# A change to a kernel

A Trainium2 kernel in Tile. Each change is traced through the code before it is run; then its result is given, and at the end why.

## The inputs

From the reference program:

~~~python
kernel_name = 'mk_gnn_resnorm_d2_gnn_r8_f751b6'
~~~

The reference program's inputs, by name, type and shape:

~~~text
x: float32 [6250, 128]
src: int32 [200000]
dst: int32 [200000]
edge_attr_128: float32 [200000, 128]
L0_gnn_Wq: float32 [8, 128, 16]
L0_gnn_Wk: float32 [8, 128, 16]
L0_gnn_Wv: float32 [8, 128, 16]
L0_gnn_Wke: float32 [8, 128, 16]
L0_gnn_Wve: float32 [8, 128, 16]
L0_gnn_gq: float32 [8, 16]
L0_gnn_bq: float32 [8, 16]
L0_gnn_gk: float32 [8, 16]
L0_gnn_bk: float32 [8, 16]
L0_gnn_gv: float32 [8, 16]
L0_gnn_bv: float32 [8, 16]
L0_gnn_gke: float32 [8, 16]
L0_gnn_bke: float32 [8, 16]
L0_gnn_gve: float32 [8, 16]
L0_gnn_bve: float32 [8, 16]
L0_gnn_relk_W: float32 [32, 16]
L0_gnn_relk_b: float32 [16]
L0_gnn_relk_g: float32 [16]
L0_gnn_relk_beta: float32 [16]
L0_gnn_relv_W: float32 [32, 16]
L0_gnn_relv_b: float32 [16]
L0_gnn_relv_g: float32 [16]
L0_gnn_relv_beta: float32 [16]
L0_gnn_z_W: float32 [16, 16]
L0_gnn_z_b: float32 [16]
L0_gnn_z_g: float32 [16]
L0_gnn_z_beta: float32 [16]
L1_gnn_W1: float32 [128, 128]
L1_gnn_b1: float32 [128]
L1_gnn_W2: float32 [128, 128]
L1_gnn_b2: float32 [128]
L1_gnn_W3: float32 [128, 128]
L1_gnn_b3: float32 [128]
~~~

## The kernel

This version passes the check below. Parts that the changes do not touch are left out, as marked.

~~~python
from contextlib import ExitStack
import numpy as np
import concourse.bass as bass
import concourse.tile as tile
from concourse import mybir
from concourse.bass import ds
FT = mybir.dt.float32
BF = mybir.dt.bfloat16
F16 = mybir.dt.float16
I32 = mybir.dt.int32
AF = mybir.ActivationFunctionType
OP = mybir.AluOpType
AX = mybir.AxisListType
PSUM = bass.MemoryType.PSUM
DRAM = bass.MemoryType.DRAM
N, E, H = 6250, 200000, 8
NTL = 49
NP = NTL * 128
NR = 6400
G, T = 56, 28
GE = G and T * 128
EP = G * GE
# ... lines 23 to 27 left out
VEC = ["gq", "bq", "gk", "bk", "gv", "bv", "gke", "bke", "gve", "bve",
       "kg", "kb", "kbeta", "vb", "vg", "vbeta", "b1", "b2", "b3"]
VI = {n: i for i, n in enumerate(VEC)}
class Gnn:
    def __init__(self, ctx, tc, et, xt, x, srcg, dstg, dstr, dstj, dstf, ds0, dge, srcf, wt, vec, blk, rows, wl, cst, out):
        self.ctx, self.tc, self.nc = ctx, tc, tc.nc
        self.et, self.xt, self.x, self.srcg, self.dstg = et, xt, x, srcg, dstg
        self.dstr, self.dstj, self.dstf, self.srcf = dstr, dstj, dstf, srcf
        self.ds0, self.dge = ds0, dge
        self.wt, self.vec, self.blk, self.rows, self.wl, self.cst, self.out = wt, vec, blk, rows, wl, cst, out
        self.run()
    def mark(self, name):
        pass
    def dram(self, name, shape, dt):
        return self.dpool.tile(shape, dt, name=name)
    def run(self):
        ctx, tc, nc = self.ctx, self.tc, self.nc
        self.dpool = ctx.enter_context(tc.tile_pool(name="dram", bufs=1, space=DRAM))
        self.cp = ctx.enter_context(tc.tile_pool(name="cp", bufs=1))
        self.TAB = self.dram("TAB", [NP, 240], FT)
        self.Q3 = self.dram("Q3", [NR, 384], BF)
# ... lines 49 to 66 stand in the diff
        self.fast_l1()
    def slow(self):
        self.sp = self.fp
        self.slow_l0()
        self.slow_l1()
    def consts(self):
        nc, cp = self.nc, self.cp
        self.ident = cp.tile([128, 128], FT, name="ident")
        nc.sync.dma_start(self.ident, self.cst[:, 248:376])
        self.bm8 = cp.tile([128, 8], FT, name="bm8")
        nc.vector.tensor_reduce(self.bm8, self.ident.rearrange("p (h d) -> p h d", d=16), axis=AX.X, op=OP.add)
        self.vc = cp.tile([128, len(VEC)], FT, name="vc")
        nc.scalar.dma_start(self.vc, self.vec)
        self.ones = cp.tile([128, 128], FT, name="ones128")
        nc.gpsimd.memset(self.ones, 1.0)
        self.eps = cp.tile([128, 1], FT, name="eps")
        nc.vector.memset(self.eps, EPS)
        self.pidx_i = cp.tile([128, 1], I32, name="pidx_i")
# ... lines 85 to 87 left out
        ii = cp.tile([128, 128], I32, name="iota_i")
# ... lines 89 to 92 left out
        nc.vector.tensor_scalar(self.par, self.pidx, 64.0, float(NTL), op0=OP.is_ge, op1=OP.mult)
        self.iob = cp.tile([128, 128], BF, name="iob")
        nc.vector.tensor_copy(self.iob, ii)
        self.identb = cp.tile([128, 128], BF, name="identb")
        nc.vector.tensor_copy(self.identb, self.ident)
        nd = self.nd = cp.tile([128, NR // 128], I32, name="nd")
        nc.gpsimd.iota(nd, pattern=[[128, NR // 128]], base=0, channel_multiplier=1)
        nc.sync.dma_start(self.NID.rearrange("(i p) o -> p (i o)", p=128), nd[:, :NTL])
# ... lines 101 to 107 left out
    def weights(self):
# ... lines 109 to 111 left out
        self.nwu = cp.tile([128, 360], FT, name="nwu")
        self.nwt = cp.tile([128, 368], FT, name="nwt")
        self.nct = cp.tile([128, 368], FT, name="nct")
        self.zm = cp.tile([128, 128], FT, name="zm")
        self.zrows = cp.tile([128, 3, 128], FT, name="zrows")
        nc.sync.dma_start(self.zrows, bass.AP(tensor=self.rows.tensor, offset=0, ap=[[0, 128], [128, 3], [1, 128]]))
        self.w123 = cp.tile([128, 3, 128], FT, name="w123")
        nc.sync.dma_start(self.w123, self.wl)
        with tc.tile_pool(name="wp", bufs=1) as wp, tc.tile_pool(name="wps", bufs=6, space=PSUM) as ps:
# ... lines 121 to 125 left out
            WQ, WK, WV, WKE, WVE = range(5)
            hp = wp.tile([128, 248], FT, name="hbpm")
            nc.sync.dma_start(hp, self.cst[:, 0:248])
            HB, PM = hp[:, 0:120], hp[:, 120:248]
            def mm(lhsT, rhs, n, dst):
                p = ps.tile([128, 512], FT, name="wpp")
                nc.tensor.matmul(p[:lhsT.shape[1], :n], lhsT, rhs, start=True, stop=True)
                self.flip = not self.flip
                if self.flip:
                    nc.vector.tensor_copy(dst, p[:lhsT.shape[1], :n])
                else:
                    nc.scalar.copy(dst, p[:lhsT.shape[1], :n])
            def mmw(i, m, n, dst):
# ... lines 139 to 152 stand in the diff
                mm(PM, z[:, :120], 120, m[:, :120])
                mmw(wi, m[:, :120], 120, dst)
            mq = wp.tile([128, 128], FT, name="mq")
            nc.vector.tensor_scalar(mq[:, :120], HB, self.col("kg"), 0.25, op0=OP.mult, op1=OP.mult)
            nc.vector.tensor_scalar(mq[:, 120:128], self.bm8, self.col("kbeta"), 0.25, op0=OP.mult, op1=OP.mult)
            z = wp.tile([128, 128], FT, name="wz", bufs=3)
# ... lines 159 to 170 stand in the diff
            nc.vector.tensor_copy(self.nct, p[:, :368])
            zl = wp.tile([128, 128], FT, name="wzl")
            nc.vector.tensor_scalar(zl[:, :120], HB, self.col("vg"), None, op0=OP.mult)
            nc.vector.tensor_scalar(zl[:, 120:128], self.bm8, self.col("vbeta"), None, op0=OP.mult)
            mm(zl, blk[:, 4, :], 128, self.zm)
    def rsq(self, out, in_, tmp):
# ... lines 177 to 220 stand in the diff
        nc.scalar.copy(outs[0], src)
        nc.gpsimd.tensor_sub(t, src, outs[0])
        nc.scalar.copy(outs[1], t)
        nc.gpsimd.tensor_sub(outs[2], t, outs[1])
    def flags(self):
        tc, nc, cp = self.tc, self.nc, self.cp
        W = EP // 128
        with tc.tile_pool(name="gp", bufs=1) as wk, tc.tile_pool(name="gps", bufs=1, space=PSUM) as ps:
            dt = wk.tile([128, W + 63], I32, name="dt")
            nc.sync.dma_start(dt, bass.AP(tensor=self.dstf.tensor, offset=0, ap=[[W, 128], [1, W + 63]]))
# ... lines 231 to 236 stand in the diff
            nc.vector.scalar_tensor_tensor(jf, dt[:, 0:W], 0.0, dt[:, 1:W + 1], op0=OP.add, op1=OP.is_gt, accum_out=v[:, 0:1])
            L = E - 127 * W
            for k, (p, c0, c1) in enumerate(((128, 0, L), (127, L, W))):
                nc.vector.scalar_tensor_tensor(jf[:p, c0:c1], dt[:p, c0:c1], 0.0, dt[:p, c0 + 63:c1 + 63],
                                               op0=OP.add, op1=OP.is_equal, accum_out=v[:p, 1 + k:2 + k])
            dgf = wk.tile([128, 2, G], FT, name="dgf")
            nc.vector.tensor_copy(dgf, dge)
            sp = wk.tile([128, G], FT, name="sp")
            nc.vector.tensor_sub(sp, dgf[:, 1, :], dgf[:, 0, :])
            nc.vector.tensor_scalar(sp, sp, -127.0, None, op0=OP.add)
            nc.vector.tensor_reduce(v[:, 3:4], sp, axis=AX.X, op=OP.max)
            nc.vector.tensor_reduce(v[:, 4:5], v[:, 0:4], axis=AX.X, op=OP.max)
            pv = ps.tile([1, 128], FT, name="ipv")
            nc.tensor.transpose(pv, v[:, 4:5], self.ident)
            vm = wk.tile([1, 1], FT, name="vm")
            nc.vector.tensor_reduce(vm, pv, axis=AX.X, op=OP.max)
            nc.vector.tensor_scalar(vm, vm, 0.0, None, op0=OP.is_le)
            fl = cp.tile([1, 1], I32, name="fl")
            nc.vector.tensor_copy(fl, vm)
            bgf = wk.tile([128, G], FT, name="bgf")
            self.bgi = cp.tile([128, G], I32, name="bgi")
# ... lines 258 to 344 stand in the diff
            def load(h):
                g, hf = divmod(h, 2)
                eb = EB[h] = w1.tile([128, HT_ * 128], FT, name="eb", bufs=3)
                nc.sync.dma_start(eb, self.et[g, :, hf * HT_ * 128:(hf + 1) * HT_ * 128])
                if hf == 0:
                    si = SI[g] = w1.tile([128, T], I32, name="si", bufs=3)
                    nc.sync.dma_start(si, self.srcg[g * 128:(g + 1) * 128, :])
            def load_g(g):
                oh = OH[g] = w1.tile([128, GE], BF, name="ohT", bufs=3)
                nc.sync.dma_start(oh, bass.AP(tensor=self.DREL.tensor, offset=self.DREL.offset + g * GE, ap=[[0, 128], [1, GE]]))
# ... lines 355 to 358 left out
            def load_q(g):
                qw = QW[g] = wk.tile([128, 384], BF, name="qw")
                nc.sync.dma_start(qw, self.Q3[ds(first(g), 128), :])
            def load_od(g):
                od = ODW[g] = w1.tile([128, 2], FT, name="odw", bufs=3)
                nc.sync.dma_start(od, self.OD[ds(first(g), 128), :])
            def onehot(g, a):
                s = slice(a * GE // 2, (a + 1) * GE // 2)
                nc.vector.tensor_scalar(OH[g][:, s], OH[g][:, s], self.pidx, None, op0=OP.is_equal)
            def u_pair(h, b):
                eb = EB[h]
                part = 0 if b < 4 else 1
                if b in (0, 4):
                    SQ["u", h, part] = w1.tile([128, 8, 240], FT, name="squ", tag="sq", bufs=3)
                sq = SQ["u", h, part]
                o = 2 * b - PARTS[part][0]
                pu = ps.tile([128, 2, 240], FT, name="pu", bufs=2)
                for k in range(2):
                    j = 2 * b + k
                    nc.tensor.matmul(pu[:, k, :], eb[:, j * 128:(j + 1) * 128], self.ewu, start=True, stop=True)
                nc.scalar.activation(sq[:, o:o + 2, :], pu, AF.Square)
            def red(kind, h, part, R):
                t0, t1 = PARTS[part]
                n = t1 - t0
                sq = SQ.pop((kind, h, part))
                if part == 0:
                    R[h] = w1.tile([128, HT_, 16], FT, name="r" + kind, bufs=2 if kind == "u" else 5)
                v = wk.tile([128, 128], FT, name="v", bufs=4)
                nc.vector.tensor_reduce(v[:, :n * 16], sq[:, :n, :].rearrange("p t (h d) -> p (t h) d", d=15), axis=AX.X, op=OP.add)
                self.rsq(R[h][:, t0:t1, :].rearrange("p t h -> p (t h)"), v[:, :n * 16], v[:, :n * 16])
            def t_pair(h, b):
                g, hf = divmod(h, 2)
                eb = EB[h]
                if b == 0:
                    Y[h] = w1.tile([128, HT_, 240], FT, name="y", bufs=5)
                y = Y[h]
                pt = ps.tile([128, 2, 240], FT, name="pt", bufs=2)
                for k in range(2):
                    j = 2 * b + k
                    nc.tensor.matmul(pt[:, k, :], eb[:, j * 128:(j + 1) * 128], self.ewt, start=True, stop=True)
                nc.vector.tensor_mul(y[:, 2 * b:2 * b + 2, :].rearrange("p t (h d) -> p (t h) d", d=15),
                                     pt.rearrange("p t (h d) -> p (t h) d", d=15),
                                     R1[h][:, 2 * b:2 * b + 2, :].rearrange("p t h -> p (t h)").unsqueeze(2).to_broadcast([128, 32, 15]))
                for k in range(2):
                    j = 2 * b + k
                    nc.gpsimd.indirect_dma_start(
                        out=y[:, j, :], out_offset=None, in_=self.TAB[:, :],
                        in_offset=bass.IndirectOffsetOnAxis(ap=SI[g][:, hf * HT_ + j:hf * HT_ + j + 1], axis=0),
                        compute_op=OP.add)
            def y2(h, part, a, n):
                if a == PARTS[part][0]:
                    SQ["y", h, part] = w1.tile([128, 8, 240], FT, name="sqy", tag="sq", bufs=3)
                sq = SQ["y", h, part]
                o = a - PARTS[part][0]
                nc.scalar.activation(sq[:, o:o + n, :], Y[h][:, a:a + n, :], AF.Square)
            def q_quad(h, b):
                g, hf = divmod(h, 2)
                t0 = 4 * b
                n = min(4, HT_ - t0)
                part = b // 2
                if b % 2 == 0:
                    SQ["p", h, part] = w1.tile([128, 8, 120], FT, name="pr", bufs=2)
                    if b == 0:
                        SQ["c", h] = wk.tile([128, HT_, 8], FT, name="cc")
# ... lines 423 to 425 left out
                for k in range(n):
                    j = hf * HT_ + t0 + k
# ... lines 428 to 431 left out
                nc.scalar.copy(SQ["c", h][:, t0:t0 + n, :], pq[:, :n, 120:128])
            def q_red(h, part):
                t0, t1 = PARTS[part]
                pr = SQ.pop(("p", h, part))
                if part == 0:
                    SQ["s", h] = wk.tile([128, HT_, 8], FT, name="s")
                nc.vector.tensor_reduce(SQ["s", h][:, t0:t1, :], hd(pr[:, :t1 - t0, :]), axis=AX.X, op=OP.add)
            def logits(h):
                g, hf = divmod(h, 2)
                s, cc = SQ.pop(("s", h)), SQ.pop(("c", h))
                if hf == 0:
                    QK[g] = w1.tile([128, T, 8], FT, name="qk", bufs=4)
                nc.gpsimd.tensor_mul(s, s, R2[h][:, :, 0:8])
                nc.gpsimd.tensor_add(QK[g][:, hf * HT_:(hf + 1) * HT_, :], s, cc)
                nc.sync.dma_start(QF[h * GE // 2:(h + 1) * GE // 2, :].rearrange("(p j) h -> p (j h)", j=HT_),
                                  QK[g][:, hf * HT_:(hf + 1) * HT_, :].rearrange("p j h -> p (j h)"))
            def lse_a(g):
                od = ODW[g]
                oi = wk.tile([128, 1], I32, name="oi")
                nc.vector.tensor_scalar(oi, od[:, 0:1], float(GE * (g + 1)), None, op0=OP.min)
                run = wk.tile([128, 512], FT, name="run")
                nc.gpsimd.indirect_dma_start(out=run, out_offset=None, in_=QF[:, :],
                                             in_offset=bass.IndirectOffsetOnAxis(ap=oi, axis=0))
                mk = wk.tile([128, 64], FT, name="mk")
                nc.vector.tensor_scalar(mk, self.iota[:, :64], od[:, 1:2], -BIG, op0=OP.is_ge, op1=OP.mult)
                SQ["l", g] = (run, mk)
            def lse_b(g):
                run, mk = SQ.pop(("l", g))
                xm = wk.tile([128, 8, 64], FT, name="xm")
                nc.gpsimd.tensor_add(xm, run.rearrange("p (s h) -> p h s", h=8), mk.unsqueeze(1).to_broadcast([128, 8, 64]))
# ... lines 462 to 464 left out
                nc.vector.tensor_scalar(nm, mx, -1.0, None, op0=OP.mult)
                se = wk.tile([128, 8], FT, name="se")
                for h in range(8):
                    nc.scalar.activation(xm[:, h, :], xm[:, h, :], AF.Exp, bias=nm[:, h:h + 1], accum_out=se[:, h:h + 1])
                nc.scalar.activation(se, se, AF.Ln)
                SQ["se", g] = (se, mx)
            def lse_c(g):
                se, mx = SQ.pop(("se", g))
                nc.vector.tensor_add(se, se, mx)
                l3 = wk.tile([128, 3, 8], BF, name="l3")
# ... lines 475 to 480 left out
            def lse_x(g, hf):
# ... lines 482 to 484 left out
                for j in range(hf * HT_, (hf + 1) * HT_):
                    for m in range(3):
                        nc.tensor.matmul(pl[:, j, :], OH[g][:, j * 128:(j + 1) * 128], L3[g][:, m, :], start=(m == 0), stop=(m == 2))
            def v_m(h):
                g, hf = divmod(h, 2)
                t0 = hf * HT_
                pl = L3["p", g]
                m = M[h] = wk.tile([128, HT_, 128], FT, name="m")
                nc.vector.tensor_sub(m[:, :, 120:128], QK[g][:, t0:t0 + HT_, :], pl[:, t0:t0 + HT_, :])
                wv = wk.tile([128, HT_, 8], FT, name="wv")
                nc.gpsimd.tensor_mul(wv, m[:, :, 120:128], R2[h][:, :, 8:16])
                nc.vector.tensor_mul(hd(m[:, :, 0:120]), hd(Y[h][:, :, 120:240]), wv.unsqueeze(3).to_broadcast([128, HT_, 8, 15]))
            def v_tr(h, b):
                g, hf = divmod(h, 2)
                t0 = 4 * b
                n = min(4, HT_ - t0)
                pE = ps.tile([128, 4, 128], BF, name="pE")
                for k in range(n):
                    j = hf * HT_ + t0 + k
                    nc.tensor.transpose(pE[:, k, :], OH[g][:, j * 128:(j + 1) * 128], self.identb)
                ohE = wk.tile([128, 4, 128], FT, name="ohE", bufs=3)
                nc.scalar.copy(ohE[:, :n, :], pE[:, :n, :])
                M["e", h, b] = ohE
            def v_seg(h, b):
                g, hf = divmod(h, 2)
                t0 = 4 * b
                n = min(4, HT_ - t0)
                ohE = M.pop(("e", h, b))
                if hf == 0 and b == 0:
                    ACC[g] = ps.tile([128, 128], FT, name="acc")
                for k in range(n):
                    j = hf * HT_ + t0 + k
                    nc.tensor.matmul(ACC[g], ohE[:, k, :], M[h][:, t0 + k, :], start=(j == 0), stop=(j == T - 1))
            def v_out(g):
                ag = wk.tile([128, 128], FT, name="agw")
                nc.scalar.copy(ag, ACC.pop(g))
                nc.gpsimd.indirect_dma_start(out=self.AGG[:, :], in_=ag, in_offset=None, compute_op=OP.add,
                                             out_offset=bass.IndirectOffsetOnAxis(ap=self.bgi[:, g:g + 1], axis=0))
            odp = w1.tile([128, NB, 4], FT, name="odp")
            oi2 = w1.tile([128, NB, 2], I32, name="oip")
            nid2 = w1.tile([128, NB, 2], I32, name="nidp")
            sf = self.srcf.rearrange("(a b) -> a b", b=1)
            def slots_start():
                nc.gpsimd.memset(odp, 0.0)
                ov = self.OD.rearrange("(q two) o -> q (two o)", two=2)
                nc.sync.dma_start(odp[:, :NB - 1, :], ov[0:3072, :].rearrange("(k p) o -> p k o", p=128))
                nc.sync.dma_start(odp[:64, NB - 1, :], ov[3072:3136, :])
                nc.scalar.copy(oi2, odp[:, :, 0:4:2])
                nc.gpsimd.iota(nid2, pattern=[[256, NB], [1, 2]], base=0, channel_multiplier=2)
            def slots(k):
                sh = [128, 2, 64]
                sr = wk.tile(sh, I32, name="sr")
                for q in range(2):
                    nc.gpsimd.indirect_dma_start(out=sr[:, q, :], out_offset=None, in_=sf,
                                                 in_offset=bass.IndirectOffsetOnAxis(ap=oi2[:, k, q:q + 1], axis=0))
                t1 = wk.tile(sh, FT, name="sl1", bufs=1)
                ti = wk.tile(sh, I32, name="sl2", bufs=1)
                nc.vector.tensor_tensor(t1, self.iota[:, :64].unsqueeze(1).to_broadcast(sh),
                                        odp[:, k, 1:4:2].unsqueeze(2).to_broadcast(sh), op=OP.is_ge)
                nc.vector.scalar_tensor_tensor(ti, t1, 12800.0, sr, op0=OP.mult, op1=OP.max)
                nc.scalar.copy(ti[:, :, 63:64], nid2[:, k, :].unsqueeze(2))
                li = wk.tile([128, 2, 128], I32, name="sl3", bufs=1)
# ... lines 547 to 549 left out
                lb = wk.tile([128, 2, 128], BF, name="sl4", bufs=1)
                nc.scalar.copy(lb, li)
                pT = ps.tile([128, 2, 128], BF, name="slT", tag="pE", bufs=1)
                for q in range(2):
                    nc.tensor.transpose(pT[:, q, :], lb[:, q, :], self.identb)
                l2 = wk.tile([128, 2, 128, 2], BF, name="sl5", bufs=1)
                for q, b in ((0, 0.0), (1, self.par)):
                    nc.scalar.activation(l2[:, q], pT[:, q, :].unsqueeze(2).to_broadcast([128, 128, 2]), AF.Identity, bias=b)
                nc.sync.dma_start(self.LH[:, :, k * 128:(k + 1) * 128, :], l2)
            def lists():
                self.lists = [self.fp.tile([128, 2, 256, 2], BF, name=f"lh{c}") for c in range(2)]
                for c in range(2):
                    nc.sync.dma_start(self.lists[c], self.LH[:, :, c * 256:(c + 1) * 256, :])
# ... lines 563 to 571 stand in the diff
                    ev.append((key, len(ev), fn, a))
                if 0 <= k + 3 - 1 < NH and k + 2 >= 2:
                    at(0.0, load, k + 2)
                if 0 <= k + 1 < NH:
                    for b in range(7):
                        at((b + 0.5) / 7, u_pair, k + 1, b)
                    at(0.70, red, "u", k + 1, 0, R1)
                    at(1.02, red, "u", k + 1, 1, R1)
                if 0 <= k < NH:
                    for b in range(7):
# ... lines 582 to 587 left out
                if 0 <= k - 1 < NH:
                    h = k - 1
                    at(0.08, y2, h, 0, 0, 4)
                    at(0.20, y2, h, 0, 4, 4)
                    at(0.36, red, "y", h, 0, R2)
                    at(0.40, y2, h, 1, 8, 3)
                    at(0.50, y2, h, 1, 11, 3)
                    at(0.66, red, "y", h, 1, R2)
                    for b in range(4):
                        at(0.15 + 0.2 * b, q_quad, h, b)
# ... lines 598 to 611 stand in the diff
                    at(0.3, lists)
                if k == 7:
                    at(0.3, self.scales, wk, ps)
                if k >= 8 and k % 4 == 0 and k // 4 - 2 < NB:
                    at(0.3, slots, k // 4 - 2)
                if k % 2 == 1 and 0 <= (k - 3) // 2 < G:
                    at(0.8, load_od, (k - 3) // 2)
                if k % 2 == 0 and 0 <= k // 2 - 2 < G:
                    g = k // 2 - 2
# ... lines 621 to 634 left out
                for _, _, fn, a in sorted(ev, key=lambda e: e[:2]):
                    self.mark(f'{fn.__name__}{a[:2]}')
                    fn(*a)
    CH = [(c * 512, 512) for c in range(12)] + [(6144, 128)]
    def fast_l1(self):
        nc, tc = self.nc, self.tc
        self.A = [self.dram(f"A{c}", [128, NTL, w], F16) for c, (_, w) in enumerate(self.CH)]
        self.X1 = self.dram("X1", [128, NP], FT)
        self.P1 = self.dram("P1", [128, NP], FT)
        with ExitStack() as c:
            w1 = self.w1 = c.enter_context(tc.tile_pool(name="f1", bufs=1, reuse_waits="tile"))
            w2 = c.enter_context(tc.tile_pool(name="f2", bufs=1, side="right", reuse_waits="tile"))
            hp = [w1.tile([128, NTL, 2, 128], F16, name="hpa"), w2.tile([128, NTL, 2, 128], F16, name="hpb")]
            self.pre = {}
            self.pre = {tag: self.t512(tag) for tag in ("ag", "xr")}
            with tc.tile_pool(name="bw", bufs=2, reuse_waits="tile") as wk, \
                    tc.tile_pool(name="bps", bufs=2, space=PSUM, reuse_waits="tile") as ps:
                self.wk, self.ps = wk, ps
                self.layer1(hp)
            with tc.tile_pool(name="gw", bufs=2, reuse_waits="tile") as wk, \
                    tc.tile_pool(name="gps", bufs=2, space=PSUM, reuse_waits="tile") as ps:
                self.wk, self.ps = wk, ps
                hp.append(w1.tile([128, NTL, 2, 128], F16, name="hpa"))
                self.layer23(hp)
    def scales(self, wk, ps):
# ... lines 660 to 665 left out
        pn = ps.tile([128, 384], FT, name="pnw", tag="pE", bufs=1)
        nc.tensor.matmul(pn, self.ones, w2, start=True, stop=True)
# ... lines 668 to 671 left out
        nc.vector.tensor_scalar(sc, sc, 2048.0, None, op0=OP.mult)
        nc.gpsimd.tensor_mul(self.ws.rearrange("p l f -> p (l f)"), wf, sc)
        pi = ps.tile([128, 3, 128], FT, name="piw", tag="pE", bufs=1)
# ... lines 675 to 677 left out
    def hphase(self, l, c, xs, hp):
        nc, ps = self.nc, self.ps
# ... lines 680 to 684 left out
        nc.scalar.copy(hp[:, t0:t0 + nt, 0, :], ph[:, :nt, :])
        nc.vector.tensor_sub(hp[:, t0:t0 + nt, 1, :], ph[:, :nt, :], hp[:, t0:t0 + nt, 0, :])
    def t512(self, tag):
        if tag in self.pre:
            return self.pre.pop(tag)
        return (self.w1 if tag in ("ag", "xr") else self.wk).tile([128, 512], FT, name=tag, tag=tag, bufs=4)
    def isq_row(self, c):
        n0, w = self.CH[c]
        t = self.t512("isr")
        self.nc.sync.dma_start(t[:, :w], bass.AP(tensor=self.ISQ.tensor, offset=self.ISQ.offset + n0, ap=[[0, 128], [1, w]]))
        return t
    def finish(self, c, hp):
        nc, wk, ps = self.nc, self.wk, self.ps
        n0, w = self.CH[c]
        B = w // 128
        rows = slice(n0, n0 + w)
# ... lines 701 to 704 left out
        def row(k):
            return self.zrows[:, k:k + 1, :].to_broadcast([128, B, 128])
        ag, xr = tl("ag"), tl("xr")
        nc.sync.dma_start(ag, self.AGG[rows, :].rearrange("(b p) f -> p b f", p=128))
        nc.sync.dma_start(xr, self.x[rows, :].rearrange("(b p) f -> p b f", p=128))
        nc.gpsimd.tensor_add(xr, xr, row(2))
        yield
        pT = ps.tile([128, 4, 128], FT, name="pT", tag="po", bufs=2)
        for i in range(B):
            nc.tensor.transpose(pT[:, i, :], ag[:, i, :], self.ident)
        at = tl("at2")
        nc.scalar.copy(at, pT[:, :B, :])
        yield
        pz = ps.tile([128, 4, 128], FT, name="pz", tag="po", bufs=2)
        for i in range(B):
            nc.tensor.matmul(pz[:, i, :], self.ones[0:1, :], self.zrows[0:1, 0, :], start=True, stop=False)
# ... lines 721 to 724 left out
        nc.vector.tensor_reduce(s, hd(z), axis=AX.X, op=OP.add)
        nc.vector.tensor_scalar(s, s, -1.0 / 16, None, op0=OP.mult)
        yield
        nc.gpsimd.tensor_add(hd(z), hd(z), s.unsqueeze(2).to_broadcast([128, B * 8, 16]))
# ... lines 729 to 731 left out
        nc.vector.tensor_reduce(v, hd(ag), axis=AX.X, op=OP.add)
        self.rsq(v, v, v)
        nc.vector.tensor_mul(hd(z), hd(z), v.unsqueeze(2).to_broadcast([128, B * 8, 16]))
# ... lines 735 to 739 left out
        nc.vector.tensor_reduce(m, z, axis=AX.X, op=OP.add)
        nc.vector.tensor_scalar(m, m, -1.0 / 128, None, op0=OP.mult)
        nc.vector.tensor_add(z, z, m.unsqueeze(2).to_broadcast([128, B, 128]))
# ... lines 743 to 745 left out
        nc.vector.tensor_reduce(v, ag, axis=AX.X, op=OP.add)
# ... lines 747 to 749 left out
        nc.vector.tensor_mul(o, z, v.unsqueeze(2).to_broadcast([128, B, 128]))
# ... lines 751 to 754 left out
        nc.scalar.copy(at, pX[:, :B, :])
# ... lines 756 to 761 left out
    def ln_act(self, x, out, B):
        nc, wk = self.nc, self.wk
        m = wk.tile([128, 4], FT, name="lm")
        v = wk.tile([128, 4], FT, name="lv")
        for i in range(B):
            nc.scalar.activation(out[:, i, :], x[:, i, :], AF.Copy, scale=-1.0 / 128, accum_out=m[:, i:i + 1])
        for i in range(B):
            nc.scalar.activation(out[:, i, :], x[:, i, :], AF.Square, bias=m[:, i:i + 1], accum_out=v[:, i:i + 1])
# ... lines 770 to 774 left out
    def layer1(self, hp):
        nc, tc, wk, ps, w1 = self.nc, self.tc, self.wk, self.ps, self.w1
        HALF = [(n0 + d, min(256, w - d), c, d) for c, (n0, w) in enumerate(self.CH) for d in range(0, w, 256)]
        io49 = w1.tile([128, 98], BF, name="io49")
        nc.scalar.copy(io49, self.iota[:, :98])
        LHC, AT, PO = dict(enumerate(self.lists)), {}, {}
        def at_tile(k):
            return wk.tile([128, NTL, 256], F16, name=f"atk{k % 3}", bufs=1)
        def pair_tile(tag, m):
            return wk.tile([128, PB, m], BF, name=tag)
        pre = {"at": at_tile(0), "ol": pair_tile("ol", 128), "oh": pair_tile("oh", 98)}
        def mm(k, part):
# ... lines 787 to 791 left out
            for t in part:
                for q in range(2):
                    nc.tensor.matmul(PO[c][:, d:d + w], hp[0][:, t, q, :], AT[k][:, t, :w],
                                     start=(t == 0 and q == 0), stop=(t == NTL - 1 and q == 1))
        def lists(c):
            n0, w = self.CH[c]
            LHC[c] = wk.tile([128, 2, 256, 2], BF, name="lhc")
            nc.sync.dma_start(LHC[c][:, :, :w // 2, :], self.LH[:, :, n0 // 2:(n0 + w) // 2, :])
        def build(k, mid):
# ... lines 801 to 805 left out
            at = AT[k] = pre.pop("at", None) or at_tile(k)
            np_ = w // 2
            nb = -(-np_ // PB)
            for b in range(nb):
                n = min(PB, np_ - b * PB)
                p0 = d // 2 + b * PB
                ol = pre.pop("ol", None) or pair_tile("ol", 128)
                oh = pre.pop("oh", None) or pair_tile("oh", 98)
                for o, io, q, m in ((ol, self.iob, 0, 64), (oh, io49, 1, 49)):
                    if q == 0:
                        nc.vector.tensor_tensor(o[:, :n, :].rearrange("p n (m t) -> p n m t", t=2),
                                                io.rearrange("p (m t) -> p m t", t=2).unsqueeze(1).to_broadcast([128, n, m, 2]),
                                                lh[:, 0, p0:p0 + n, :].unsqueeze(2).to_broadcast([128, n, m, 2]), op=OP.is_equal)
                    else:
                        nc.vector.tensor_tensor(o[:, :n, :].rearrange("p n (m t) -> p n m t", t=2),
                                                io.rearrange("p (m t) -> p m t", t=2).unsqueeze(1).to_broadcast([128, n, m, 2]),
                                                lh[:, 1, p0:p0 + n, :].unsqueeze(2).to_broadcast([128, n, m, 2]), op=OP.is_equal)
                for b2 in range(0, n, 8):
                    pA = ps.tile([128, 2, 512], FT, name="pA")
                    for i in range(8):
                        nc.tensor.matmul(pA[:, i // 4, (i % 4) * 98:(i % 4) * 98 + 98], ol[:, b2 + i, :], oh[:, b2 + i, :],
                                         start=True, stop=True)
                    col = 2 * (b * PB + b2)
                    nc.scalar.copy(at[:, :, col:col + 16].rearrange("p h (q n) -> p q n h", q=2),
# ... lines 830 to 835 left out
        T_ = list(range(NTL))
        self.finish_all(hp[0])
        for k in range(len(HALF) + LAG):
            def mid(b, nb):
                mm(k - LAG, T_[NTL * b // nb:NTL * (b + 1) // nb])
            if k < LAG:
                with tc.high_priority(offset=HP):
                    build(k, mid)
            elif k < len(HALF):
# ... lines 845 to 847 left out
            if k >= LAG:
                n0, w, c, d = HALF[k - LAG]
                if d + w == self.CH[c][1]:
                    self.post(0, c, PO.pop(c), hp[1])
# ... lines 852 to 858 left out
    def post(self, l, c, po, hp):
        self.mark(f"post{l},{c}")
        nc, wk, ps = self.nc, self.wk, self.ps
# ... lines 862 to 868 left out
        nc.vector.scalar_tensor_tensor(c1[:, :w], po[:, :w], self.iv[:, l:l + 1], isr[:, :w], op0=OP.mult, op1=OP.mult)
# ... lines 870 to 883 left out
        sq = self.t512("ag")
# ... lines 885 to 904 left out
        nc, wk, ps = self.nc, self.wk, self.ps
# ... lines 906 to 918 left out
    def ranges(self):
        tc, nc = self.tc, self.nc
        self.LH = self.dram("LH", [2, NTL], I32)
        with tc.tile_pool(name="rp", bufs=1) as wk, tc.tile_pool(name="rps", bufs=1, space=PSUM) as ps:
# ... lines 923 to 962 left out
    def slow_l0(self):
# ... lines 964 to 969 left out
        zt = self.sp.tile([128, 8], FT, name="zt8")
# ... lines 971 to 973 left out
        with tc.tile_pool(name="s1", bufs=2) as wk, tc.tile_pool(name="s1p", bufs=2, space=PSUM) as ps:
            with tc.For_i(0, G) as g:
# ... lines 976 to 983 left out
                for j in range(T):
# ... lines 985 to 991 left out
                    pu = ps.tile([128, 512], FT, name="pu")
                    nc.tensor.matmul(pu[:, :240], e, self.ewu, start=True, stop=True)
                    nc.tensor.matmul(pu[:, 256:496], e, self.ewt, start=True, stop=True)
                    sq = wk.tile([128, 240], FT, name="sq")
                    nc.scalar.activation(sq, pu[:, :240], AF.Square)
                    v = wk.tile([128, 2, 16], FT, name="v")
                    lt = wk.tile([128, 16], FT, name="lt")
# ... lines 999 to 1007 left out
                    lt2 = wk.tile([128, 16], FT, name="lt")
# ... lines 1009 to 1023 left out
        with tc.tile_pool(name="s2", bufs=2) as wk, tc.tile_pool(name="s2a", bufs=1) as w1, \
                tc.tile_pool(name="s2p", bufs=1, space=PSUM) as ps:
# ... lines 1026 to 1075 left out
        with tc.tile_pool(name="s3", bufs=2) as wk:
# ... lines 1077 to 1102 left out
    def slow_sum(self, fill, dest, src):
        tc, nc = self.tc, self.nc
        with tc.tile_pool(name="ss", bufs=2) as wk, tc.tile_pool(name="ssa", bufs=1) as w1, \
                tc.tile_pool(name="ssp", bufs=1, space=PSUM) as ps:
# ... lines 1107 to 1149 left out
    def finish_batch(self, wk, ps, b, out):
        nc, B = self.nc, 7
        rows = slice(b * B * 128, (b + 1) * B * 128)
# ... lines 1153 to 1156 left out
        pT = ps.tile([128, 8, 128], FT, name="pT")
        for i in range(B):
            nc.tensor.transpose(pT[:, i, :], ag[:, i, :], self.ident)
        at = wk.tile([128, B, 128], FT, name="at")
# ... lines 1161 to 1181 left out
    def slow_l1(self):
# ... lines 1183 to 1187 left out
        with tc.tile_pool(name="fp", bufs=2) as wk, tc.tile_pool(name="fps", bufs=1, space=PSUM) as ps:
# ... lines 1189 to 1194 left out
        nc.sync.dma_start(brow, bass.AP(tensor=self.rows.tensor, offset=3 * 128, ap=[[0, 128], [128, 3], [1, 128]]))
        B = 7
        for l in range(3):
            src = self.x1 if l == 0 else xg
            with tc.tile_pool(name="lp", bufs=2) as wk, tc.tile_pool(name="lps", bufs=2, space=PSUM) as ps:
                for b in range(NTL // B):
                    pT = ps.tile([128, 8, 128], FT, name="pT")
                    for i in range(B):
                        nc.tensor.transpose(pT[:, i, :], src[:, b * B + i, :], self.ident)
                    at = wk.tile([128, B, 128], FT, name="at")
# ... lines 1205 to 1218 left out
            with tc.tile_pool(name="lq", bufs=2) as wk:
                for b in range(NTL // B):
                    rows = slice(b * B * 128, (b + 1) * B * 128)
# ... lines 1222 to 1229 left out
                    if l < 2:
                        sq = wk.tile([128, B, 128], FT, name="sq")
# ... lines 1232 to 1249 left out
def layout(inp):
# ... lines 1251 to 1261 left out
    src, dst = a("src"), a("dst")
    sp, dp = pad(src, EP, 0), pad(dst, EP, N)
# ... lines 1264 to 1274 left out
    def t8(v):
        return np.tile(v, 8)
# ... lines 1277 to 1285 left out
    wk, wv = a(L + "relk_W"), a(L + "relv_W")
# ... lines 1287 to 1314 left out
~~~

## The check

Each version is built for the chip and then run in the instruction-level simulator with its race detector on. The run must end, and the outputs must be finite and agree with the reference within bounds. A version can fail by a data race, a semaphore race, a deadlock, NaN or inf, wrong values, a read of memory that it has not written, or a refusal by the build. The simulator fills memory that was never written with NaN and refuses most reads of bytes that still belong to an earlier tile. Tile gives a tile its slot at its first write; tiles of one tag take their slots in the order in which the code first writes them, while other ready work may be reordered; a deadlock over slots is found when the kernel is built. The race detector takes semaphore waits and drains, with what follows from them, as order. Queue order serves between TensorE's matmuls and transposes, except in the row-tile case below; on another engine it does not order a compute instruction's write after an earlier compute instruction's read, whatever the distance. It also counts as data races, when nothing orders them, two engines on one PSUM bank and 32-partition quadrant, reads included; two matmuls from different row tiles of one tiling mode into one bank and quadrant; and two Pool instructions in which different Q7 cores both read or both write the same 16 partitions, the cores being counted from each operand's start partition. A wait on an engine's compute instruction covers its earlier compute instructions. Most reads of SBUF or PSUM bytes last written under another tensor's name are refused, padding included.

## Change 1, to the kernel above

~~~diff
--- before.py
+++ after.py
@@ -49,18 +49,18 @@
         self.AGG = self.dram("AGG", [NR, 128], FT)
         self.NID = self.dram("NID", [NP, 1], I32)
         self.DEG = self.dram("DEG", [NR, 1], FT)
+        self.QF = self.dram("QF", [EP + 128, 8], FT)
         self.exp_ln_table()
         fast = self.flags()
         self.weights()
         with tc.If(fast > 0) as cmp:
-            self.tables(self.drel, self.fast)
+            self.tables(self.index, self.fast)
         with cmp.Else():
-            self.tables(lambda: None, self.slow)
+            self.tables(lambda c, ps: [], self.slow)
     def tables(self, pre, rest):
         with ExitStack() as c:
             self.fp = c.enter_context(self.tc.tile_pool(name="fastc", bufs=1))
-            pre()
-            self.nodes()
+            self.nodes(pre)
             rest()
     def fast(self):
         self.fast_l0()
@@ -139,14 +139,13 @@
                 mm(wt[:, i, :], m, n, dst)
             mmw(WKE, HB, 120, self.ewu[:, 0:120])
             mmw(WVE, HB, 120, self.ewu[:, 120:240])
-            mmw(WQ, HB, 120, self.nwu[:, 0:120])
-            mmw(WK, HB, 120, self.nwu[:, 120:240])
-            mmw(WV, HB, 120, self.nwu[:, 240:360])
+            for i, wi in enumerate((WK, WV, WQ)):
+                mmw(wi, HB, 120, self.nwu[:, 120 * i:120 * i + 120])
             y = wp.tile([128, 4, 120], FT, name="wy")
             for i in range(4):
                 mm(blk[:, i, :], HB, 120, y[:, i, :])
             for yi, g, wi, dst in ((0, "gke", WKE, self.ewt[:, 0:120]), (2, "gve", WVE, self.ewt[:, 120:240]),
-                                   (1, "gk", WK, self.nwt[:, 128:248]), (3, "gv", WV, self.nwt[:, 248:368])):
+                                   (1, "gk", WK, self.nwt[:, 0:120]), (3, "gv", WV, self.nwt[:, 120:240])):
                 z = wp.tile([128, 128], FT, name="wz", bufs=3)
                 m = wp.tile([128, 128], FT, name="wm", bufs=3)
                 nc.vector.tensor_scalar(z[:, :120], y[:, yi, :], self.col(g), None, op0=OP.mult)
@@ -159,12 +158,12 @@
             m = wp.tile([128, 128], FT, name="wm", bufs=3)
             nc.vector.tensor_scalar(z, mq, self.col("gq"), None, op0=OP.mult)
             mm(PM, z, 128, m)
-            mmw(WQ, m, 128, self.nwt[:, 0:128])
+            mmw(WQ, m, 128, self.nwt[:, 240:368])
             def bc(n):
                 return self.col(n).to_broadcast([128, 128])
             p = ps.tile([128, 512], FT, name="wpp")
-            nc.tensor.matmul(p[:, 0:128], bc("bq"), mq, start=True, stop=True)
-            for o, b1, y1, b2, y2, b3 in ((128, "bk", 1, "bke", 0, "kb"), (248, "bv", 3, "bve", 2, "vb")):
+            nc.tensor.matmul(p[:, 240:368], bc("bq"), mq, start=True, stop=True)
+            for o, b1, y1, b2, y2, b3 in ((0, "bk", 1, "bke", 0, "kb"), (120, "bv", 3, "bve", 2, "vb")):
                 nc.tensor.matmul(p[:, o:o + 120], bc(b1), y[:, y1, :], start=True, stop=False)
                 nc.tensor.matmul(p[:, o:o + 120], bc(b2), y[:, y2, :], start=False, stop=False)
                 nc.tensor.matmul(p[:, o:o + 120], bc(b3), HB, start=False, stop=True)
@@ -177,44 +176,61 @@
         nc = self.nc
         nc.scalar.activation(tmp, in_, AF.Ln, bias=self.eps, scale=1.0 / 16)
         nc.scalar.activation(out, tmp, AF.Exp, scale=-0.5)
-    def nodes(self):
+    def nodes(self, index):
         tc, nc = self.tc, self.nc
         B = 7
-        with tc.tile_pool(name="np", bufs=2) as wk, tc.tile_pool(name="nps", bufs=2, space=PSUM) as ps:
-            zt = wk.tile([128, 384], BF, name="zt")
-            nc.vector.memset(zt, 0.0)
-            nc.sync.dma_start(self.Q3[NP:NR, :], zt)
-            for b in range(NTL // B):
-                xb = wk.tile([128, B * 128], FT, name="xb")
+        NBT = NTL // B
+        with ExitStack() as c:
+            wk = c.enter_context(tc.tile_pool(name="np", bufs=2, reuse_waits="tile"))
+            ps = c.enter_context(tc.tile_pool(name="nps", bufs=3, space=PSUM, reuse_waits="tile"))
+            steps = index(c, ps)
+            zt = wk.tile([128, 384], BF, name="zt", bufs=1)
+            nc.gpsimd.memset(zt, 0.0)
+            nc.scalar.dma_start(self.Q3[NP:NR, :], zt)
+            XB, R = {}, {}
+            def load(b):
+                xb = XB[b] = wk.tile([128, B * 128], FT, name="xb", bufs=3)
                 nc.sync.dma_start(xb, self.xt[:, b * B * 128:(b + 1) * B * 128])
+            def u(b):
                 sq = wk.tile([128, B, 360], FT, name="sq")
                 for i in range(B):
                     pu = ps.tile([128, 512], FT, name="pu")
-                    nc.tensor.matmul(pu[:, :360], xb[:, i * 128:(i + 1) * 128], self.nwu, start=True, stop=True)
+                    nc.tensor.matmul(pu[:, :360], XB[b][:, i * 128:(i + 1) * 128], self.nwu, start=True, stop=True)
                     nc.scalar.activation(sq[:, i, :], pu[:, :360], AF.Square)
                 var = wk.tile([128, B * 24], FT, name="var")
                 nc.vector.tensor_reduce(var, sq.rearrange("p b (h d) -> p (b h) d", d=15), axis=AX.X, op=OP.add)
-                r = wk.tile([128, B, 24], FT, name="r")
-                lt = wk.tile([128, B * 24], FT, name="lt")
-                self.rsq(r.rearrange("p b h -> p (b h)"), var, lt)
+                r = R[b] = wk.tile([128, B, 24], FT, name="r")
+                self.rsq(r.rearrange("p b h -> p (b h)"), var, var)
+            def t(b):
+                xb, r = XB.pop(b), R.pop(b)
                 res = wk.tile([128, B, 368], FT, name="res")
                 for i in range(B):
                     pt = ps.tile([128, 512], FT, name="pt")
                     nc.tensor.matmul(pt[:, :368], xb[:, i * 128:(i + 1) * 128], self.nwt, start=True, stop=True)
-                    nc.vector.tensor_mul(res[:, i, 0:120].rearrange("p (h d) -> p h d", d=15),
-                                         pt[:, 0:120].rearrange("p (h d) -> p h d", d=15),
-                                         r[:, i, 0:8].unsqueeze(2).to_broadcast([128, 8, 15]))
-                    nc.vector.tensor_mul(res[:, i, 120:128], pt[:, 120:128], r[:, i, 0:8])
-                    nc.vector.tensor_mul(res[:, i, 128:368].rearrange("p (h d) -> p h d", d=15),
-                                         pt[:, 128:368].rearrange("p (h d) -> p h d", d=15),
-                                         r[:, i, 8:24].unsqueeze(2).to_broadcast([128, 16, 15]))
-                nc.gpsimd.tensor_add(res, res, self.nct.unsqueeze(1).to_broadcast([128, B, 368]))
+                    nc.vector.tensor_mul(res[:, i, 0:360].rearrange("p (h d) -> p h d", d=15),
+                                         pt[:, 0:360].rearrange("p (h d) -> p h d", d=15),
+                                         r[:, i, :].unsqueeze(2).to_broadcast([128, 24, 15]))
+                    nc.vector.tensor_mul(res[:, i, 360:368], pt[:, 360:368], r[:, i, 16:24])
+                cc = self.nct.unsqueeze(1).to_broadcast([128, B, 368])
+                nc.gpsimd.tensor_add(res[:, :, 0:240], res[:, :, 0:240], cc[:, :, 0:240])
+                nc.vector.tensor_add(res[:, :, 240:368], res[:, :, 240:368], cc[:, :, 240:368])
+                rows = slice(b * B * 128, (b + 1) * B * 128)
+                nc.sync.dma_start(self.TAB[rows, :].rearrange("(b p) f -> p b f", p=128), res[:, :, 0:240])
                 q3 = wk.tile([128, B, 3, 128], BF, name="q3")
-                self.split3(wk, [q3[:, :, k, :] for k in range(3)], res[:, :, 0:128], [128, B, 128])
-                rows = slice(b * B * 128, (b + 1) * B * 128)
-                nc.sync.dma_start(self.TAB[rows, :].rearrange("(b p) f -> p b f", p=128), res[:, :, 128:368])
+                self.split3(wk, [q3[:, :, k, :] for k in range(3)], res[:, :, 240:368], [128, B, 128])
                 nc.sync.dma_start(self.Q3[rows, :].rearrange("(b p) f -> p b f", p=128),
                                   q3.rearrange("p b k f -> p b (k f)"))
+            load(0)
+            load(1)
+            for b in range(NBT + 1):
+                if b + 2 < NBT:
+                    load(b + 2)
+                if b < NBT:
+                    u(b)
+                for fn in steps[len(steps) * b // (NBT + 1):len(steps) * (b + 1) // (NBT + 1)]:
+                    fn()
+                if b:
+                    t(b - 1)
     def split3(self, wk, outs, src, shape):
         nc = self.nc
         t = wk.tile(shape, FT, name="spl")
@@ -231,6 +247,13 @@
             dge = wk.tile([128, 2, G], I32, name="dgei")
             nc.scalar.dma_start(dge, bass.AP(tensor=self.dge.tensor, offset=0, ap=[[0, 128], [G, 2], [1, G]]))
             self.consts()
+            z = wk.tile([128, 1600], FT, name="mz")
+            nc.gpsimd.memset(z, 0.0)
+            for t, n in ((self.AGG, NR), (self.QF, (EP + 128) * 8 // 128)):
+                tv = t.rearrange("(p a) b -> p (a b)", p=128)
+                for a in range(0, n, 1600):
+                    m = min(1600, n - a)
+                    nc.scalar.dma_start(tv[:, a:a + m], z[:, :m])
             v = wk.tile([128, 5], FT, name="viol")
             nc.vector.memset(v, 0.0)
             jf = wk.tile([128, W], FT, name="jf")
@@ -258,87 +281,79 @@
             nc.vector.tensor_scalar(bgf, dgf[:, 0, :], self.pidx, None, op0=OP.add)
             nc.vector.tensor_copy(self.bgi, bgf)
         return nc.values_load(fl[0:1, 0:1], min_val=0, max_val=1, skip_runtime_bounds_check_because="a comparison's result")
-    def drel(self):
+    def index(self, c, ps):
         tc, nc = self.tc, self.nc
+        NC = NR // 128
         self.OFF = self.dram("OFF", [NR + 128], FT)
         self.OD = self.dram("OD", [NR, 2], FT)
         self.ISQ = self.dram("ISQ", [NR], FT)
         self.DREL = self.dram("DREL", [G, GE], BF)
-        with tc.tile_pool(name="dp", bufs=1, reuse_waits="tile") as wk:
-            dj = wk.tile([G, GE], I32, name="dj")
-            nc.scalar.dma_start(dj, self.dstj)
-            dr = wk.tile([G, GE], BF, name="drb")
+        wk = c.enter_context(tc.tile_pool(name="ip", bufs=1, reuse_waits="tile"))
+        st = wk.tile([128, 448], I32, name="st")
+        nc.scalar.dma_start(st, bass.AP(tensor=self.ds0.tensor, offset=0, ap=[[0, 128], [1, 448]]))
+        dj = wk.tile([G, GE], I32, name="dj")
+        nc.scalar.dma_start(dj, self.dstj)
+        dr = wk.tile([G, GE], BF, name="drb")
+        stf = wk.tile([128, 448], FT, name="stf")
+        ones = wk.tile([128, 448], FT, name="ones448")
+        nc.gpsimd.memset(ones, 1.0)
+        tail = wk.tile([1, 128], FT, name="tail")
+        nc.gpsimd.memset(tail, float(EP))
+        ndf, ndh, cnt, jb, cnt2 = (wk.tile([128, NC], FT, name=n) for n in ("ndf", "ndh", "cnt", "jb", "cnt2"))
+        jbi = wk.tile([128, NC], I32, name="jbi")
+        d448 = self.dstf[0:EP].rearrange("(a b) -> a b", b=448)
+        def start():
+            nc.scalar.copy(stf, st)
+            nc.scalar.copy(ndf, self.nd)
+            nc.vector.tensor_scalar(ndh, ndf, -0.5, None, op0=OP.add)
             d0 = wk.tile([G, 1], FT, name="d0")
             nc.vector.tensor_copy(d0, dj[:, 0:1])
             nc.vector.tensor_scalar(dr, dj, d0, None, op0=OP.subtract)
             nc.scalar.dma_start(self.DREL, dr)
-    def index(self, f, v, ps):
-        nc = self.nc
-        NC = NR // 128
-        st, jbi = v[:, 0:448], v[:, 448:448 + NC]
-        stf, ones, jk = (f[:, k * 448:(k + 1) * 448] for k in range(3))
-        ndf, cnt, jb, cnt2 = (f[:, 1344 + k * 64:1344 + k * 64 + NC] for k in range(4))
-        od = f[:NC, 1600:1856].rearrange("p (a b) -> p a b", b=2)
-        offT, nxt, dg = (f[:NC, 1856 + k * 128:1984 + k * 128] for k in range(3))
-        tail = f[0:1, 2240:2368]
-        d448 = self.dstf[0:EP].rearrange("(a b) -> a b", b=448)
-        def start():
-            nc.scalar.dma_start(st, bass.AP(tensor=self.ds0.tensor, offset=0, ap=[[0, 128], [1, 448]]))
-            nc.gpsimd.memset(ones, 1.0)
-            nc.gpsimd.memset(tail, float(EP))
-            nc.scalar.copy(stf, st)
-            nc.scalar.copy(ndf, self.nd)
+        def less(src, i, out):
+            jk = wk.tile([128, 448], FT, name="jk")
+            nc.vector.scalar_tensor_tensor(jk, src, ndf[:, i:i + 1], ones, op0=OP.is_lt, op1=OP.mult, accum_out=out[:, i:i + 1])
         def level1(i0, i1):
             for i in range(i0, i1):
-                nc.vector.scalar_tensor_tensor(jk, stf, ndf[:, i:i + 1], ones, op0=OP.is_lt, op1=OP.mult,
-                                               accum_out=cnt[:, i:i + 1])
+                less(stf, i, cnt)
             nc.vector.tensor_scalar(jb[:, i0:i1], cnt[:, i0:i1], -1.0, 0.0, op0=OP.add, op1=OP.max)
             nc.vector.tensor_copy(jbi[:, i0:i1], jb[:, i0:i1])
         def level2(i0, i1):
             for i in range(i0, i1):
-                o = 500 + 448 * (i % 6)
-                rw = v[:, o:o + 448]
+                rw = wk.tile([128, 448], I32, name="rw", bufs=4)
                 nc.gpsimd.indirect_dma_start(out=rw, out_offset=None, in_=d448,
                                              in_offset=bass.IndirectOffsetOnAxis(ap=jbi[:, i:i + 1], axis=0))
-                nc.vector.scalar_tensor_tensor(jk, rw, ndf[:, i:i + 1], ones, op0=OP.is_lt, op1=OP.mult,
-                                               accum_out=cnt2[:, i:i + 1])
+                less(rw, i, cnt2)
         def end():
             nc.vector.scalar_tensor_tensor(cnt, jb, 448.0, cnt2, op0=OP.mult, op1=OP.add)
-            pT = ps.tile([NC, 128], FT, name="ipT", tag="pE", bufs=1)
+            pT = ps.tile([NC, 128], FT, name="ipT", bufs=1)
             nc.tensor.transpose(pT, cnt, self.ident)
+            od = wk.tile([NC, 128, 2], FT, name="od")
+            offT, nxt, dg = (wk.tile([NC, 128], FT, name=n) for n in ("offT", "nxt", "dgT"))
             nc.scalar.copy(offT, pT)
             nc.scalar.copy(od[:, :, 0], pT)
-            nc.sync.dma_start(self.OFF[0:NR].rearrange("(a b) -> a b", b=128), offT)
-            nc.sync.dma_start(self.OFF[NR:NR + 128].rearrange("(a b) -> a b", b=128), tail)
-            nc.sync.dma_start(nxt, self.OFF[1:NR + 1].rearrange("(a b) -> a b", b=128))
+            nc.scalar.dma_start(self.OFF[0:NR].rearrange("(a b) -> a b", b=128), offT)
+            nc.scalar.dma_start(self.OFF[NR:NR + 128].rearrange("(a b) -> a b", b=128), tail)
+            nc.scalar.dma_start(nxt, self.OFF[1:NR + 1].rearrange("(a b) -> a b", b=128))
             nc.gpsimd.tensor_sub(dg, nxt, offT)
-            nc.scalar.copy(od[:, :, 1], dg)
-            nc.sync.dma_start(self.OD.rearrange("(a b) o -> a (b o)", b=128), od.rearrange("a b o -> a (b o)"))
+            nc.gpsimd.tensor_copy(od[:, :, 1], dg)
+            nc.gpsimd.dma_start(self.OD.rearrange("(a b) o -> a (b o)", b=128), od.rearrange("a b o -> a (b o)"))
             nc.scalar.activation(dg, dg, AF.Ln, bias=1.0)
             nc.scalar.activation(dg, dg, AF.Exp, scale=-0.5)
-            nc.sync.dma_start(self.ISQ.rearrange("(a b) -> a b", b=128), dg)
-        return start, level1, level2, end
+            nc.scalar.dma_start(self.ISQ.rearrange("(a b) -> a b", b=128), dg)
+        start()
+        return [lambda i=i: level1(i, i + 10) for i in range(0, NC, 10)] + \
+            [lambda i=i: level2(i, min(i + 7, NC)) for i in range(0, NC, 7)] + [end]
     def fast_l0(self):
         tc, nc = self.tc, self.nc
         HT_ = T // 2
         PARTS = ((0, 8), (8, 14))
-        QF = self.dram("QF", [EP + 128, 8], FT)
+        QF = self.QF
         self.LH = self.dram("LH2", [128, 2, NB * 128, 2], BF)
         with ExitStack() as c:
             wk = c.enter_context(tc.tile_pool(name="lw", bufs=2))
             w1 = c.enter_context(tc.tile_pool(name="lw1", bufs=1))
             ps = c.enter_context(tc.tile_pool(name="lps", bufs=1, space=PSUM))
-            z = w1.tile([128, 1920], FT, name="mz", tag="sq", bufs=3)
-            nc.gpsimd.memset(z, 0.0)
-            q = (EP + 128) * 8 // 128
-            qv = QF.rearrange("(p a) b -> p (a b)", p=128)
-            for a in range(0, q, 1920):
-                n = min(1920, q - a)
-                nc.sync.dma_start(qv[:, a:a + n], z[:, :n])
-            av = self.AGG.rearrange("(p a) b -> p (a b)", p=128)
-            for a in range(0, NR, 1920):
-                n = min(1920, NR - a)
-                nc.sync.dma_start(av[:, a:a + n], z[:, :n])
             EB, SI, OH, QW, ODW, Y, R1, R2, QK, SQ, L3, M, ACC = ({} for _ in range(13))
             def hd(ap):
                 return ap.rearrange("p t (h d) -> p t h d", d=15)
@@ -563,9 +578,6 @@
             NH = 2 * G
             load(0)
             load(1)
-            ix_start, ix1, ix2, ix_end = self.index(w1.tile([128, HT_ * 240], FT, name="ixf", tag="y", bufs=5),
-                                                    w1.tile([128, HT_ * 240], I32, name="ixi", tag="y", bufs=5), ps)
-            ix_start()
             for k in range(-1, NH + 5):
                 ev = []
                 def at(key, fn, *a):
@@ -598,14 +610,6 @@
                     at(0.45, q_red, h, 0)
                     at(0.90, q_red, h, 1)
                     at(0.97, logits, h)
-                if k < 3:
-                    for i in range(5):
-                        if k == -1:
-                            at(0.2 * i, ix1, 10 * i, 10 * i + 10)
-                        elif k < 2:
-                            at(0.2 * i, ix2, 25 * k + 5 * i, 25 * k + 5 * i + 5)
-                    if k == 2:
-                        at(-0.01, ix_end)
                 if k == 5:
                     at(0.5, slots_start)
                 if k == NH - 4:
~~~

### Trace

1. Hunks in order.
 - `run`/`tables`: `QF` [EP+128, 8] moves out of `fast_l0` and ahead of the `If`. `nodes(pre)` receives the index builder, and the slow branch passes `lambda c, ps: []`.
 - `weights`: `nwu`, `nwt` and `nct` columns are permuted from Q,K,V to K,V,Q.
 - `nodes`: becomes a pipeline with `xb` bufs=3 and PSUM bufs=3. `var` is the in-place rsq temporary, and `res` is split at 240.
 - `flags`: zero tile `mz` [128,1600], with scalar-queue DMAs to AGG and QF.
 - `drel` is merged into `index`, with pool `ip` and its own tiles. `ipT` sits in `nps`. Some DMAs move from sync to scalar or gpsimd.
 - `fast_l0`: the zero fill, the `ixf`/`ixi` tiles of tag `y` and the index steps are removed.

2. Column permutation. `enumerate((WK, WV, WQ))` gives `nwu` K 0:120, V 120:240, Q 240:360. After Square and reduction over d=15, `r` has 24 columns: K 0:8, V 8:16, Q 16:24. `nwt` has K at 0:120, V at 120:240, Q at 240:368. `res[:, i, 0:360]` views as 24x15 and is multiplied by `r[:, i, :]` broadcast, so heads match. `res[:, i, 360:368]` takes `r[:, i, 16:24]`, the Q columns. The bias `p` has bq at 240:368, bk at 0:120, bv at 120:240, so `nct` 0:368 is fully written. Was the old order K,V inside TAB? Old `res[:, :, 128:368]` was K then V, 240 wide; the new `res[:, :, 0:240]` is the same. Q3 takes 128 columns in both.

3. Accumulation in `p`. Could one group's start spoil another? Each start clears the whole bank's bits, but the bq group is complete in one matmul, and the group at 0 ends with `start=False, stop=True` before the group at 120 starts. Cleared bits leave data intact, so finished groups keep their values.

4. Zero fill. AGG: 6400*128/128 = 6400 columns per partition, four chunks of 1600. QF: EP = 56*28*128 = 200704; (200832*8)/128 = 12552 = 7*1600 + 1352, so the last `m` is 1352. `t.rearrange("(p a) b -> p (a b)")` gives a=50 and a=1569, exact. `z` is memset by Pool before the reads. `mz` dies with pool `gp`; later tiles on those bytes get waits from the framework, since the DMA reads are accesses of the tile. AGG and QF are DRAM tiles, so the later accumulate in `v_out` and the write in `logits` depend on these writes through the same tile names. All bytes of QF that `run` gathers are zeroed before, as previously.

5. Step split. NC = 50. `level1` for i = 0,10,..,40 covers 0..49. `level2` for i = 0,7,..,49 gives eight steps, the last (49,50). With `end` that is 5+8+1 = 14. The slices at 14*b//8 are 0,1,3,5,7,8,10,12,14: nothing is dropped, and the order is kept. The first `level2` is item 5, in the slice 5:7 at b=3, after all `level1` items. `jb` and `cnt2` have every column written before `end` reads them. Lambdas bind `i=i`, so there is no late-binding fault. In the slow branch the list is empty and the slices are empty.

6. Slots of `xb`. Iteration b writes `load(b+2)`, while `t(b-1)` still has to read xb(b-1). At b=1, load(3) needs slot 0, whose last reader is t(0), written later in the code. Is that a cycle? t(0)'s matmuls need xb0, `nwt` and a `pt` slot. The `pt` slot is freed by Vector multiplies into `res`, which need `r` of u(0). None of these needs xb3. u(1) needs xb1, already loaded. So load(3) waits and other ready work goes on. At b=4, load(6) needs xb3's slot, read last by t(3); t(3) needs a `res` slot, freed by t(1)'s TAB store and split, whose sync stores do not need load(6) or any later load. Even if load(6) stood in front of t(3)'s stores on sync, for its slot it waits for t(3)'s matmuls, not for those stores. No cycle. At b=5..7 there is no load.

7. Other slots. `r` bufs=2: r0, r1 are live at b=1, and r2 in u(2) needs t(0), already written. `sq`, `var`, `res`, `q3` and `spl` are consumed in the same call. `jk` bufs=1 is written only by Vector and never read. `rw` bufs=4: each is read at once by `less`, so the fifth write waits on the first read, with no later dependency. `ndh` is written and never read, which is harmless.

8. PSUM. `pu` 3 + `pt` 3 + `ipT` 1 = 7 banks of 8; `wps` and `gps` are closed by then. Transposed [50,128] FT is 512 bytes, one bank. `pE` in `lps` loses one user; its remaining users keep one slot.

9. SBUF. The `np` tags sum to about 74 KB: xb 10.8, sq 20.2, res 20.6, q3 10.8, spl 7.2, the rest small. `ip`: dj 14.3, dr 7.2, st/stf/ones/jk 7.2, rw 7.2, under 40 KB with the rest. The `cp` constants printed are about 11 KB. Far from the roughly 208 KiB which the Trainium skill's SBUF page gives.

10. `end`. OFF is written by two scalar DMAs and read by `nxt` from OFF[1:6401]. The DMA page of the Trainium skill says one queue does not order this; the wait must be on the completion semaphore. OFF is a tracked tile, so that wait is generated. `nxt` element 6400 comes from `tail` = EP, memset in `index`. `gpsimd.tensor_copy(od[:, :, 1], dg)` reads SBUF, legal for Pool; both Pool instructions start at partition 0, so cores keep their partitions. `activation(dg, dg, Ln)` overwrites dg after Pool's read: a tracked cross-engine WAR. `od` column 0 comes from ScalarE's PSUM read. Pool never touches PSUM. The OD DMA has equal dtypes, allowed from gpsimd.

11. `nodes` operands. `self.rsq(..., var, var)` is in-place Ln, then Exp from `var`: a same-engine RAW that gets a wait as a tile dependency. `gpsimd.tensor_add` on 0:240 and `vector.tensor_add` on 240:368 touch disjoint columns. `cc` slices a broadcast view within 368. The `zt` memset on Pool is SBUF bf16.

12. Removed blocks. The `sq` and `y` tags lose early users; no explicit waits went with them. DREL, OD and ISQ are written in `nodes` before `load_g`, `load_od` and `isq_row`. `self.QF` is bound in `run` before `QF = self.QF`. Lines 1026 to 1102 of the slow path are left out, so its use of AGG and QF cannot be seen.

13. Weighing. No fault was followed to a failure. The riskiest new access is load(b+2) into a slot still owed to `t(b-1)`, closed by the fact that `xb, r = XB.pop(b), R.pop(b)` and its matmuls need only earlier loads. Next is the cross-queue path OFF, nxt, dg, od, covered by tile tracking. The forecast is a pass.

Verdict before the run: it passes the check (chance of passing: 86 in 100).

### Result

The version passed the check.

## Why change 1 passed

A near version read memory that it had not written, or went out of bounds:

~~~text
RuntimeError: Attempt to read data for sbuf tensor jb_289 (id: 63) accessed memory that's partially uninitialized
~~~

From that version to this one:

~~~diff
--- before.py
+++ after.py
@@ -228,5 +228,5 @@
                 if b < NBT:
                     u(b)
-                for fn in steps[b::NBT + 1]:
+                for fn in steps[len(steps) * b // (NBT + 1):len(steps) * (b + 1) // (NBT + 1)]:
                     fn()
                 if b:
@@ -250,8 +250,9 @@
             z = wk.tile([128, 1600], FT, name="mz")
             nc.gpsimd.memset(z, 0.0)
-            nc.scalar.dma_start(self.QF[EP:EP + 128, :], z[:, 0:8])
-            av = self.AGG.rearrange("(p a) b -> p (a b)", p=128)
-            for a in range(0, NR, 1600):
-                nc.scalar.dma_start(av[:, a:a + 1600], z)
+            for t, n in ((self.AGG, NR), (self.QF, (EP + 128) * 8 // 128)):
+                tv = t.rearrange("(p a) b -> p (a b)", p=128)
+                for a in range(0, n, 1600):
+                    m = min(1600, n - a)
+                    nc.scalar.dma_start(tv[:, a:a + m], z[:, :m])
             v = wk.tile([128, 5], FT, name="viol")
             nc.vector.memset(v, 0.0)
@@ -343,5 +344,5 @@
         start()
         return [lambda i=i: level1(i, i + 10) for i in range(0, NC, 10)] + \
-            [lambda: None] * 3 + [lambda i=i: level2(i, min(i + 7, NC)) for i in range(0, NC, 7)] + [end]
+            [lambda i=i: level2(i, min(i + 7, NC)) for i in range(0, NC, 7)] + [end]
     def fast_l0(self):
         tc, nc = self.tc, self.nc
~~~

The easiest place to break is the spreading of the index steps over the `nodes` loop. `end` reads all 50 columns of `jb`, and `level1` writes them ten at a time, so `end` must come after all five `level1` items. The slice `steps[len(steps) * b // (NBT + 1):len(steps) * (b + 1) // (NBT + 1)]` gives each trip a contiguous run of the 14 items, with bounds 0, 1, 3, 5, 7, 8, 10, 12, 14. List order is kept, and `end` comes in the last trip.

The near version ran `steps[b::NBT + 1]` on 17 items (5 + 3 + 8 + 1). Trip 0 took items 0, 8 and 16: `level1(0, 10)`, the first `level2`, then `end`. At `scalar_tensor_tensor(cnt, jb, 448.0, cnt2, ...)` only columns 0 to 9 of `jb` had been written, which is the "partially uninitialized" read of `jb_289` in the message. The message names the tensor and not the instruction, but `end` is the only step that reads all of `jb`. The other hunk of the diff, the wider zero fill of `QF`, does not touch `jb`.

The rule comes from the code and the message: Tile orders a read after writes already traced, and cannot order it after a write that the code issues later. On a chip, `end` would have used stale bytes for `OFF`, `OD` and `ISQ` (not run).

The trace in hindsight. The forecast was right. Step 5 decided it: its bounds and item order recount correctly, 14 items with `level1` first and `end` last. Step 13 ranks `load(b+2)` as riskiest. That access is sound, but the near run failed on the step order. False number in step 9: "under 40 KB with the rest". The `ip` tiles come to 35840 bytes for the large ones plus 4276 for the small ones, 40116 bytes. Also "about 74 KB" for `np`: the tags sum to 72896 bytes. Neither threatens space. Step 9 guessed at the `cp` constants, some of which are left out, and step 12 left the slow path open. The pass settles that the version builds within space and without a slot deadlock.

To carry over. When a list of dependent steps is dealt out over loop trips, write out which items each trip receives and confirm that every consumer's items come after all its producers. A strided deal `[b::n]` reorders a list of more than n items, while contiguous slices keep it in order.
